# A change to a kernel

A Trainium2 kernel in raw Bass. Each change is traced through the code before it is run; then its result is given, and at the end why.

## The inputs

From the reference program:

~~~python
kernel_name = 'mk_cond_resid_d2_seqx_r2_c152d2'
~~~

The reference program's inputs, by name, type and shape:

~~~text
x: float32 [4, 1024, 1024]
fside_BxSx1_0: float32 [4, 1024, 1]
cond_2048: float32 [4, 1024]
L1_cond_W_emb: float32 [1024, 2048]
L1_cond_b_emb: float32 [2048]
L1_cond_g_norm: float32 [1024]
L1_cond_W_qkv: float32 [1024, 3072]
L1_cond_g_q: float32 [64]
L1_cond_g_k: float32 [64]
L1_cond_W_out: float32 [1024, 1024]
~~~

## The kernel

This version passes the check below. Parts that the changes do not touch are left out, as marked.

~~~python
from contextlib import ExitStack
import concourse.bass as bass
from concourse import mybir
F32 = mybir.dt.float32
F32R = mybir.dt.float32r
BF16 = mybir.dt.bfloat16
I32 = mybir.dt.int32
U8 = mybir.dt.uint8
ALU = mybir.AluOpType
ACT = mybir.ActivationFunctionType
AX = mybir.AxisListType.X
P = 128
LOWEST = -3.4028234663852886e38
SIGN = -2147483648
def wait(e, sem, value):
    if not isinstance(value, int) or value > 0:
        e.wait_ge(sem, value)
def wait_apart(e, sem, value, passed):
    e.wait_ge(sem, value)
    if not isinstance(value, int):
        e.sem_inc(passed, 1)
def cond_block(nc, x, s_in, cond, w_emb, b_emb, g_norm, w_qkv, g_q, g_k, w_out, out, ctx):
    B, N, D = x.shape
    T = N // P
    KT = D // P
    DH = g_q.shape[0]
    HEADS = D // DH
    PAIRS = HEADS // 2
    TOPK = 10240
    STEPS = 32
    UNROLL = 8
    WARM = 12
    EPS = 1e-6
    HALF = N // 2
    CHUNK = T * N // 4
    NC = B * KT
    assert T == 8 and KT == 8 and PAIRS == 8 and HALF == 512 and DH == 64
    def sem(name):
        return ctx.enter_context(nc.semaphore(name))
    def sb(name, shape, dt=F32):
        return ctx.enter_context(nc.sbuf_tensor(name, shape, dt))
    keys = sb("keys", [P, T, N])
    wh = sb("wh", [P, KT, 3, P], F32R)
    pt = sb("pt", [P, 2, N])
    stage = sb("stage", [P, 4, P], F32R)
    sq = sb("sq", [P, 4, DH])
    qkn = sb("qkn", [P, 2, 4, DH])
    otok = sb("otok", [P, T, P])
    ostg = sb("ostg", [P, N])
    trash = sb("trash", [P, CHUNK], U8)
# ... lines 51 to 71 left out
    flip2 = sb("flip2", [P, 2], I32)
    thr_f = thr.bitcast(F32)
    inner = ExitStack()
    xn = inner.enter_context(nc.sbuf_tensor("xn", [P, 2, KT, N], F32R))
    wl = inner.enter_context(nc.sbuf_tensor("wl", [P, KT, 3, P], F32R))
    v2 = inner.enter_context(nc.sbuf_tensor("v2", [P, 2, T, 2, DH + 1], F32))
    heads_t = inner.enter_context(nc.sbuf_tensor("heads_t", [DH + 1, N], F32))
    sB0 = inner.enter_context(nc.sbuf_tensor("sB0", [P, 4, N], F32R))
    sA0 = inner.enter_context(nc.sbuf_tensor("sA0", [P, 4, N], F32R))
    sB1 = inner.enter_context(nc.sbuf_tensor("sB1", [P, 4, N], F32R))
    sA1 = inner.enter_context(nc.sbuf_tensor("sA1", [P, 4, N], F32R))
    inner.close()
    sA, sB = [sA0, sA1], [sB0, sB1]
    wemb_v = sb("wemb", [P, KT, 2 * N])
    wf = sb("wf", [P, KT, 3, P])
    oTt = sb("oTt", [P, 2, KT, P])
    sb("v2_rest", [P, 2 * T * 2 * (DH + 1) - 2 * N])
    xtmp = sb("xtmp", [P, 2, HALF])
    wo = sb("wo", [P, KT, N])
    xin = sb("xin", [P, 2, N])
    xr = sb("xr", [P, 4, N])
# ... lines 93 to 96 left out
    w_full, w_high, w_low = (a[:].rearrange("p k s c -> p (k s c)") for a in (wf, wh, wl))
    tb = eqm
    mask = xr[:].rearrange("p a n -> p (a n)").bitcast(BF16)
    ones = stage[:].rearrange("p a n -> p (a n)").bitcast(BF16)[:, 0:HALF]
    mask_cuts = [0, 3072, 5632, 7168, T * N]
    cond_rows = pt[0:B, :, :]
    xres, yout = pt[:, 0, :], pt[:, 1, :]
    pst = ctx.enter_context(nc.psum_tensor("pst", [P, 4, HALF], F32))
    ppv = ctx.enter_context(nc.psum_tensor("ppv", [P, 2, HALF], F32))
    pax = ctx.enter_context(nc.psum_tensor("pax", [P, 2, HALF], F32))
    paxr = pax[:].bitcast(F32R)
    d_par, d_wemb, d_gqk, d_s, d_tb, d_w, d_wo = (
        sem(n) for n in ("d_par", "d_wemb", "d_gqk", "d_s", "d_tb", "d_w", "d_wo"))
# ... lines 110 to 115 left out
        sem(n) for n in ("c_pool", "c_cst", "c_par", "c_parT", "c_cnd", "c_rows", "c_cndT"))
    k_max, k_key, k_exp, k_diag = sem("k_max"), sem("k_key"), sem("k_exp"), sem("k_diag")
    passed = sem("passed")
    y_mask, y_sum, y_up = sem("y_mask"), sem("y_sum"), sem("y_up")
    z_init, z_cnt, z_sum, z_tot, z_up = (sem(n) for n in ("z_init", "z_cnt", "z_sum", "z_tot", "z_up"))
    f_dve, f_tri, f_x1, f_sq, f_rs, f_xr, f_xt, f_ev = (
        sem(n) for n in ("f_dve", "f_tri", "f_x1", "f_sq", "f_rs", "f_xr", "f_xt", "f_ev"))
    a_qkv, a_sq, a_v, a_ss, a_rs, a_hi, a_lo, a_tr, a_ev, a_row, a_g, a_qk = (
        sem(n) for n in ("a_qkv", "a_sq", "a_v", "a_ss", "a_rs", "a_hi", "a_lo", "a_tr", "a_ev", "a_row", "a_g", "a_qk"))
    m_s, m_mx, m_cb, m_row, m_ev = (sem(n) for n in ("m_s", "m_mx", "m_cb", "m_row", "m_ev"))
    t_st, t_ex, t_pv, t_mv, t_tk, t_rl, t_on, t_ot, t_oe = (
        sem(n) for n in ("t_st", "t_ex", "t_pv", "t_mv", "t_tk", "t_rl", "t_on", "t_ot", "t_oe"))
    o_wi, o_mm, o_add = sem("o_wi"), sem("o_mm"), sem("o_add")
    d_ost = sem("d_ost")
    d_oin = [sem(f"d_oin{t}") for t in range(2)]
    w_h, w_l, f_lo, c_one = (sem(n) for n in ("w_h", "w_l", "f_lo", "c_one"))
    oT_scr = nc.dram_tensor("oT_scr", [D, N], F32, kind="Internal").ap()
    oT_pairs = oT_scr.rearrange("(i p) n -> p i n", p=P)
    x_v = x.rearrange("b (p t) n -> b p t n", t=T)
    out_v = out.rearrange("b (p t) n -> b p t n", t=T)
    wqkv_v = w_qkv.rearrange("(k p) (s i c) -> p k s i c", p=P, s=3, i=PAIRS)
    def qkv_bank(alone, t):
        return ppv[:, 0, :] if alone and t % 2 else pax[:, 0, :]
    def max_banks(alone, j):
        return ppv if alone and (j + j // T) % 2 else pax
    def heads_of(k, t):
        return ostg[:, t * P:(t + 1) * P] if k == KT - 1 else oTt[:, t % 2, k, :]
    CST = 2
    class Sync:
        def __init__(self, e):
            self.e = e
        def setup(self):
# ... lines 148 to 153 left out
            e.dma_start(gqk[:, 0, :], g_q.partition_broadcast(P)).then_inc(d_gqk, 16)
            e.dma_start(gqk[:, 1, :], g_k.partition_broadcast(P)).then_inc(d_gqk, 16)
            e.dma_start(wemb_v[:], w_emb.rearrange("(k p) n -> p k n", p=P)).then_inc(d_wemb, 16)
            self.load_w(0)
            e.sem_inc(d_ost, 16)
        def load_keys(self, b):
            e = self.e
            for t in range(T):
                e.dma_start(keys[:, t, :], x_v[b, :, t, :]).then_inc(d_key[t], 16)
                if t == 0:
                    e.dma_start(tb[:], cond[b, :].partition_broadcast(P)).then_inc(d_tb, 16)
        def load_w(self, i):
            for s in range(3):
                self.e.dma_start(wf[:, :, s, :], wqkv_v[:, :, s, i, :]).then_inc(d_w, 16)
        def search_alone(self, b):
            pass
        def x_tile(self, b, t):
            self.e.dma_start(xin[:, t % 2, :], x_v[b, :, t, :]).then_inc(d_xin[t % 2], 16)
# ... lines 172 to 202 left out
                            self.residual(ob, t + 1, c)
                    if t + 2 < T:
                        self.heads_tile(ob, t + 2)
        def heads_tile(self, b, t):
            e = self.e
            if t > 1:
                e.wait_ge(o_mm, 2 * T * b + 2 * (t - 1))
            e.dma_start(oTt[:, t % 2, 0:KT - 1, :],
                        oT_pairs[:, 0:KT - 1, t * P:(t + 1) * P]).then_inc(d_oin[t % 2], 16)
        def residual(self, b, t, c):
            self.e.dma_start(xres[:, c * HALF:(c + 1) * HALF],
                             out_v[b, :, t, c * HALF:(c + 1) * HALF]).then_inc(d_res[c], 16)
        def prep_alone(self, b, kb):
            e = self.e
            if kb is not None:
                e.wait_ge(f_xr, T * (b + 1))
                self.load_keys(kb)
            e.wait_ge(a_qkv, T * (PAIRS * b + 1))
            self.load_w(1)
        def pair(self, b, i, par, search, prep, first):
            e, gp = self.e, PAIRS * b + i
            if not first:
                for h in range(2):
                    e.wait_ge(t_oe, 2 * (gp - 1) + h + 1)
                    e.dma_start(oT_pairs[:, i - 1, h * HALF:(h + 1) * HALF],
                                ostg[:, h * HALF:(h + 1) * HALF]).then_inc(d_ost, 16)
            if prep:
                wait_apart(e, a_qkv, T * (gp + 2), passed)
                self.load_w((i + 2) % PAIRS)
            else:
                e.wait_ge(t_pv, CST + 2 * T * gp)
                e.dma_start(wo[:], w_out.rearrange("(k p) n -> p k n", p=P)).then_inc(d_wo, 16)
        def finish(self):
            for c in range(2):
                self.e.wait_ge(d_y[c], 16 * T * B)
                self.e.wait_ge(d_x1[c], 16 * T // 2 * B)
    class Pool:
        def __init__(self, e):
            self.e = e
        def setup(self):
# ... lines 243 to 255 left out
            e.wait_ge(a_g, 1)
            for t in range(T):
                self.keys_tile(0, t)
            self.split_w(0)
        def split_w(self, n):
            e = self.e
            for c in range(3):
                cols = slice(c * N, (c + 1) * N)
                e.wait_ge(w_h, 3 * n + c + 1)
                e.tensor_tensor(w_low[:, cols], w_full[:, cols], w_high[:, cols].bitcast(F32),
                                ALU.subtract).then_inc(w_l, 1)
        def keys_tile(self, b, t):
            e, k = self.e, T * b + t
            wait_apart(e, k_key, 3 * k + 3, passed)
            e.affine_select(out=keys[:, t, :], in_=keys[:, t, :], compare_op=ALU.not_equal, fill=LOWEST,
                            base=t, pattern=[[-1, N]], channel_multiplier=T).then_inc(k_diag, 1)
            wait_apart(e, k_diag, k + 1, passed)
        def search_alone(self, b):
            pass
        def boundary(self, ob, fb):
# ... lines 276 to 278 left out
            for t in range(T):
# ... lines 280 to 284 left out
                if t % 4 == 3:
                    for k in range(KT):
                        m = 2 * KT * fb + KT * (t // 4) + k
                        cols = slice(t // 4 * HALF, (t // 4 + 1) * HALF)
                        e.wait_ge(f_ev, m + 1)
                        e.tensor_tensor(xn[:, 1, k, cols], xtmp[:, k % 2, :], xn[:, 0, k, cols].bitcast(F32),
                                        ALU.subtract).then_inc(f_lo, 1)
        def prep_tile(self, gp, t):
            e, u = self.e, T * gp + t
            cols = slice(4 * (t % 2), 4 * (t % 2) + 4)
            st, qk = stage, qkn[:, t % 2]
            wait_apart(e, a_ss, u + 1, passed)
            e.tensor_scalar(rs[:, cols], ss[:, cols], 1.0 / DH, EPS, ALU.mult, ALU.add).then_inc(a_rs, 1)
            e.wait_ge(a_rs, 4 * u + 1)
            e.tensor_tensor(rs[:, cols], rs[:, cols], half4[:], ALU.pow).then_inc(a_rs, 1)
            wait_apart(e, a_qk, u + 1, passed)
            e.wait_ge(a_rs, 4 * u + 2)
            e.tensor_tensor(qk, qk, rs[:, cols].unsqueeze(2).broadcast_to([P, 4, DH]), ALU.mult).then_inc(a_rs, 1)
            e.wait_ge(a_rs, 4 * u + 3)
            e.tensor_tensor(qk[:, 0:2, :], qk[:, 0:2, :], gain_qk[:].unsqueeze(1).broadcast_to([P, 2, DH]),
                            ALU.mult).then_inc(a_rs, 1)
            if not isinstance(u, int) or u > 0:
                wait_apart(e, a_tr, u, passed)
            wait_apart(e, a_rs, 4 * u + 4, passed)
            e.tensor_copy(st[:, 0:2, 0:DH], qk[:, 0:2, :])
            e.tensor_copy(st[:, 2:4, DH:P], qk[:, 2:4, :]).then_inc(a_hi, 1)
        def prep_rows(self, gp, par, tiles):
            e = self.e
            wait_apart(e, a_qkv, T * gp + 1, passed)
            wait_apart(e, a_hi, tiles, passed)
            wait_apart(e, w_l, 3 * (gp + 1), passed)
            e.memset(sA[par][DH:DH + 1, 0:2, :].bitcast(F32), 0.0).then_inc(a_row, 1)
            e.memset(sA[par][DH:DH + 1, 2:4, :].bitcast(F32), -1.0).then_inc(a_row, 1)
            wait_apart(e, a_row, 2 * (gp + 1), passed)
        def prep_alone(self, b, kb):
            gp = PAIRS * b
            for t in range(T):
                self.prep_tile(gp, t)
                if t == 0:
                    e = self.e
                    wait_apart(e, a_qkv, T * gp + 1, passed)
                    e.memset(v2[:, :, :, :, DH:DH + 1], 1.0).then_inc(c_one, 1)
                    wait_apart(e, c_one, b + 1, passed)
                    self.prep_rows(gp, 0, T * gp + 1)
                if kb is not None and t > 0:
                    self.keys_tile(kb, t - 1)
            if kb is not None:
                self.keys_tile(kb, T - 1)
            self.split_w(gp + 1)
        def pair(self, b, i, par, search, prep, first):
            e, gp = self.e, PAIRS * b + i
            if prep:
                self.prep_rows(gp + 1, 1 - par, T * (gp + 1))
            else:
                wait_apart(e, d_wo, 16 * (b + 1), passed)
                for k in range(KT):
                    cols = slice(k * P, (k + 1) * P)
                    w = e.tensor_tensor(wo[:, k, cols], wo[:, k, cols], ident, ALU.add)
                w.then_inc(o_wi, 1)
            for t in range(T):
                if prep:
                    self.prep_tile(gp + 1, t)
            if prep:
                self.split_w(gp + 2)
        def finish(self):
            pass
    class Scalar:
        def __init__(self, e):
            self.e = e
        def setup(self):
# ... lines 355 to 358 left out
            e.activation(carry[:], half4[:, 0:1], ACT.Copy).then_inc(t_ex, CST)
            e.wait_ge(c_par, 1)
            e.activation(paramsT[:], pax[:, 0, 0:NC + 24], ACT.Copy).then_inc(c_parT, 1)
            for c in range(3):
                self.split_w(0, c)
        def split_w(self, n, c):
            e, cols = self.e, slice(c * N, (c + 1) * N)
            e.wait_ge(d_w, 48 * (n + 1))
            e.activation(w_high[:, cols], w_full[:, cols], ACT.Copy).then_inc(w_h, 1)
        def keys_tile(self, b, t):
            e, k = self.e, T * b + t
            e.wait_ge(k_max, 2 * k + 2)
            e.activation(keys[:, t, :], keys[:, t, :], ACT.Exp, bias=knm[:, t:t + 1],
                         accum_out=kz[:, t:t + 1]).then_inc(k_exp, 1)
        def search_alone(self, b):
            pass
        def boundary(self, ob, fb):
# ... lines 376 to 379 left out
            if fb is not None:
                for g in range(2):
# ... lines 382 to 395 left out
                    for k in range(KT):
                        m = 2 * KT * fb + KT * g + k
                        wait_apart(e, f_xt, m + 1, passed)
                        e.activation(xn[:, 0, k, g * HALF:(g + 1) * HALF], ppv[:, k % 2, :], ACT.Identity,
                                     scale=gain[:, k, bass.ds(fb, 1)], bias=gain[:, KT + k, bass.ds(fb, 1)])
                        if not isinstance(m, int) or m > 1:
                            wait_apart(e, f_lo, m - 1, passed)
                        e.activation(xtmp[:, k % 2, :], ppv[:, k % 2, :], ACT.Identity,
                                     scale=gain[:, k, bass.ds(fb, 1)],
                                     bias=gain[:, KT + k, bass.ds(fb, 1)]).then_inc(f_ev, 1)
            if ob is not None:
# ... lines 407 to 413 left out
        def prep_tile(self, gp, par, t, alone=False, z=None):
            e, u = self.e, T * gp + t
            bank = qkv_bank(alone, t)
            e.wait_ge(a_qkv, u + 1)
            if z is not None:
                self.search_tot(z)
            wait(e, a_ss, u)
            e.activation(sq[:].rearrange("p h d -> p (h d)"), bank[:, 0:4 * DH], ACT.Square).then_inc(a_sq, 1)
            wait(e, a_lo, u - 1)
            e.activation(qkn[:, t % 2].rearrange("p h d -> p (h d)"), bank[:, 0:4 * DH], ACT.Copy).then_inc(a_qk, 1)
            e.activation(v2[:, par, t, :, 0:DH], bank[:, 4 * DH:6 * DH].rearrange("p (h d) -> p h d", h=2),
                         ACT.Copy).then_inc(a_v, 1)
        def stack_tile(self, gp, par, t):
            e, u = self.e, T * gp + t
            e.wait_ge(a_tr, u + 1)
            src = pax[:, 1, :].rearrange("p (h c) -> p h c", h=4)
            cols = slice(t * P, (t + 1) * P)
            e.activation(sB[par][:, :, cols], src, ACT.Copy)
            e.activation(sA[par][0:DH, 2:4, cols], src[DH:P, 2:4, :], ACT.Copy)
            e.activation(sA[par][0:DH, 0:2, cols], src[0:DH, 0:2, :], ACT.Copy).then_inc(a_ev, 1)
        def max_row(self, gp, par, hh):
            e = self.e
            e.wait_ge(m_row, 2 * gp + hh + 1)
            e.activation(sA[par][DH:DH + 1, hh, :], pax[DH:DH + 1, :, :].rearrange("p a b -> p (a b)"),
                         ACT.Copy).then_inc(m_ev, 1)
        def exp(self, gp, hh, kt):
            e, w = self.e, T * (2 * gp + hh) + kt
            e.wait_ge(t_st, w + 1)
            e.wait_ge(t_pv, CST + w - 1)
            e.activation(pt[:, kt % 2, :], pst[:, 2 * (kt % 2):2 * (kt % 2) + 2, :].rearrange("p a b -> p (a b)"),
                         ACT.Exp, scale=DH ** -0.5).then_inc(t_ex, 1)
        def out_move(self, gp, hh):
            e, g = self.e, 2 * gp + hh
            e.wait_ge(t_pv, CST + T * (g + 1))
            e.activation(heads_t[:], ppv[0:DH + 1, :, :].rearrange("p a b -> p (a b)"), ACT.Copy).then_inc(t_mv, 1)
        def out_rows(self, gp, h, stored):
            e = self.e
            wait_apart(e, t_ot, 2 * gp + h + 1, passed)
            if stored is not None:
                e.wait_ge(d_ost, 32 * stored + 16)
            e.activation(ostg[:, h * HALF:(h + 1) * HALF], pax[:, 1, :], ACT.Copy).then_inc(t_oe, 1)
        def prep_alone(self, b, kb):
            gp = PAIRS * b
            for t in range(T):
                self.prep_tile(gp, 0, t, True)
                if kb is not None:
                    self.keys_tile(kb, t)
                if t > 1:
                    self.stack_tile(gp, 0, t - 2)
            self.stack_tile(gp, 0, T - 2)
            self.stack_tile(gp, 0, T - 1)
            for c in range(3):
                self.split_w(gp + 1, c)
            self.max_row(gp, 0, 0)
        def pair(self, b, i, par, search, prep, first):
            gp = PAIRS * b + i
            self.exp(gp, 0, 0)
            self.max_row(gp, par, 1)
            for t in range(T):
                if t < T - 1:
                    self.exp(gp, 0, t + 1)
                else:
                    self.exp(gp, 1, 0)
                    self.out_move(gp, 0)
                if t == 0 and not first:
                    self.out_rows(gp - 1, 0, (PAIRS - 1) * b + i - 1)
                if prep:
                    if t > 1:
                        self.stack_tile(gp + 1, 1 - par, t - 2)
                    self.prep_tile(gp + 1, 1 - par, t, z=step_before(b, i, t) if search else None)
                elif search and t in (0, 4):
                    self.search_tot(step_before(b, i, t // 2))
                if t == 0 and not first:
                    self.out_rows(gp - 1, 1, None)
            for t in range(T):
                if t < T - 1:
                    self.exp(gp, 1, t + 1)
                if search and not prep and t in (0, 4, 7):
                    self.search_tot(STEPS * b + 4 * i + {0: 1, 4: 2, 7: 3}[t])
                if prep and t < 2:
                    self.stack_tile(gp + 1, 1 - par, T - 2 + t)
                if prep and t == T // 2:
                    self.max_row(gp + 1, 1 - par, 0)
                if prep and t in (3, 5, 6):
                    self.split_w(gp + 2, (3, 5, 6).index(t))
            self.out_move(gp, 1)
        def finish(self):
            pass
    class Vector:
        def __init__(self, e):
            self.e = e
# ... lines 505 to 673 left out
        def row_max(self, gp, j, alone=False):
# ... lines 675 to 693 left out
        def prep_alone(self, b, kb):
            gp = PAIRS * b
            for t in range(T):
                if kb is not None:
                    self.keys_first(kb, t)
                self.prep_sums(gp, t)
                if t > 0:
                    self.prep_split(gp, t - 1)
                if kb is not None and t > 0:
                    self.keys_last(kb, t - 1)
            self.prep_split(gp, T - 1)
            if kb is not None:
                self.keys_last(kb, T - 1)
            for j in range(2 * T):
                self.row_max(gp, j, True)
        def pair(self, b, i, par, search, prep, first):
            gp = PAIRS * b + i
            if search and first:
                self.search_init(b + 1)
            z = STEPS * b + 4 * i
            for t in range(T):
                before = step_before(b, i, t) if search else None
                if prep:
                    self.prep_sums(gp + 1, t)
                    if t == T - 1:
                        self.normalise(gp, 0)
                    if t > 0:
                        self.prep_split(gp + 1, t - 1)
                    if before is not None:
                        self.search_update(before)
                    if search:
                        self.search_count(z + t // 2, 2 * (t % 2))
                    if t == T - 1:
                        self.prep_split(gp + 1, t)
                    if search:
                        self.search_count(z + t // 2, 2 * (t % 2) + 1)
                else:
                    if t == T // 2:
                        self.normalise(gp, 0)
                    if before is not None:
                        self.search_update(before)
                    if search:
                        self.search_count(z + t // 2, 2 * (t % 2))
                        self.search_count(z + t // 2, 2 * (t % 2) + 1)
            if search and not prep:
                self.search_update(z + 3)
            if prep:
                for j in range(2 * T):
                    self.row_max(gp + 1, j)
            self.normalise(gp, 1)
        def finish(self):
            pass
    class Tensor:
        def __init__(self, e):
            self.e = e
# ... lines 749 to 829 left out
            i.then_inc(o_mm, 1)
        def prep_tile(self, gp, t, alone=False, z=None):
            e, u = self.e, T * gp + t
            if t == 0:
                e.wait_ge(w_l, 3 * (gp + 1))
            elif t > 1 or not alone:
                e.wait_ge(a_v, u - 1 if alone else u)
            for k in range(KT):
                for m, (a, w) in enumerate(((0, wh), (0, wl), (1, wh))):
                    i = e.matmul(qkv_bank(alone, t)[:, 0:6 * DH], xn[:, a, k, t * P:(t + 1) * P],
                                 w[:, k, :, :].rearrange("p s c -> p (s c)"), start=(k == 0 and m == 0),
                                 stop=(k == KT - 1 and m == 2))
            i.then_inc(a_qkv, 1)
            if z is not None:
                self.search_sum(z)
        def search_sum(self, z):
            e = self.e
            e.wait_ge(z_cnt, CST + 4 * z + 4)
            e.matmul(pax[:, 0, 6 * DH:6 * DH + 4], allp[:], cnt[:, 0:4], start=True, stop=True).then_inc(z_sum, 1)
        def transpose_tile(self, gp, t):
            e, u = self.e, T * gp + t
            e.wait_ge(a_lo, u + 1)
            if t > 0:
                e.wait_ge(a_ev, u)
            for h in range(4):
                i = e.transpose(paxr[:, 1, h * P:(h + 1) * P], stage[:, h, :], identr[:])
            i.then_inc(a_tr, 1)
        def score_max(self, gp, par, j, alone=False):
# ... lines 858 to 871 left out
        def max_row(self, gp, hh):
            e = self.e
            e.wait_ge(m_cb, 2 * gp + hh + 1)
            for q in range(T):
                i = e.matmul(pax[0:DH + 1, q // 4, (q % 4) * P:(q % 4 + 1) * P], mz[:, hh, q:q + DH + 1],
                             identr[:], start=True, stop=True)
            i.then_inc(m_row, 1)
        def scores(self, gp, par, hh, kt):
            e, w = self.e, T * (2 * gp + hh) + kt
            if kt == 0:
                e.wait_ge(m_ev, 2 * gp + hh + 1)
            e.wait_ge(t_ex, CST + w - 1)
            for m, (op, k) in enumerate(((sA[par], DH + 1), (sB[par], P))):
                for c in range(2):
                    i = e.matmul(pst[:, 2 * (kt % 2) + c, :], op[0:k, 2 + hh, kt * P:(kt + 1) * P],
                                 op[0:k, hh, c * HALF:(c + 1) * HALF], start=(m == 0), stop=(m == 1),
                                 skip_group_check=True)
            i.then_inc(t_st, 1)
        def values(self, gp, par, hh, kt, between=None, first=None):
            e, w = self.e, T * (2 * gp + hh) + kt
            if kt == 0:
                if first is not None:
                    e.wait_ge(c_one, first)
                e.wait_ge(t_on, CST + 2 * gp + hh)
            e.wait_ge(t_ex, CST + w + 1)
            for c in range(2):
                i = e.matmul(ppv[0:DH + 1, c, :], v2[:, par, kt, hh, :], pt[:, kt % 2, c * HALF:(c + 1) * HALF],
                             start=(kt == 0), stop=(kt == T - 1))
                if c == 0 and between is not None:
                    between()
            i.then_inc(t_pv, 1)
        def out_tokens(self, gp, hh):
            e, g = self.e, 2 * gp + hh
# ... lines 905 to 919 left out
        def prep_alone(self, b, kb):
            e, gp = self.e, PAIRS * b
            wait(e, t_oe, 2 * gp)
            e.wait_ge(f_lo, 2 * KT * (b + 1))
            if isinstance(gp, int) and gp == 0:
                e.wait_ge(c_cndT, 2)
                e.wait_ge(d_gqk, 32)
            for t in range(T):
                self.prep_tile(gp, t, True)
                if t > 1:
                    self.transpose_tile(gp, t - 2)
            self.transpose_tile(gp, T - 2)
            self.transpose_tile(gp, T - 1)
            for j in range(2 * T):
                self.score_max(gp, 0, j, True)
                if j == T:
                    self.max_row(gp, 0)
        def pair(self, b, i, par, search, prep, first):
            e, gp = self.e, PAIRS * b + i
            self.scores(gp, par, 0, 0)
            if not first:
                self.out_tokens(gp - 1, 1)
            self.max_row(gp, 1)
            for t in range(T):
                if t < T - 1:
                    self.scores(gp, par, 0, t + 1)
                else:
                    self.scores(gp, par, 1, 0)
                self.values(gp, par, 0, t, first=b + 1 if first and t == 0 else None)
                if t == 0:
                    e.wait_ge(m_ev, 2 * gp + 2)
                    if not first:
                        self.out_rows(gp - 1, 0)
                if prep and t > 1:
                    if t == 2 and not first:
                        e.wait_ge(t_oe, 2 * gp)
                    self.transpose_tile(gp + 1, t - 2)
                if prep:
                    self.prep_tile(gp + 1, t, z=step_before(b, i, t) if search else None)
                elif search and t in (0, 4):
                    self.search_sum(step_before(b, i, t // 2))
                if t == 0 and not first:
                    self.out_rows(gp - 1, 1)
            gaps = ["row" if n == 9 else (n if n < 8 else n - 2 if n > 9 else None)
                    for n in range(3 * T - 6)] if prep else [None] * (3 * T - 6)
            def fill():
                what = gaps.pop(0)
                if what == "row":
                    self.max_row(gp + 1, 0)
                elif what is not None:
                    self.score_max(gp + 1, 1 - par, what)
            self.out_tokens(gp, 0)
            self.scores(gp, par, 1, 1)
            if prep:
                self.transpose_tile(gp + 1, T - 2)
            self.scores(gp, par, 1, 2)
            self.values(gp, par, 1, 0)
            if search and not prep:
                self.search_sum(STEPS * b + 4 * i + 1)
            if prep:
                self.transpose_tile(gp + 1, T - 1)
            self.values(gp, par, 1, 1)
            fill()
            for t in range(2, T):
                if t < T - 1:
                    self.scores(gp, par, 1, t + 1)
                    fill()
                self.values(gp, par, 1, t, fill)
                fill()
                if search and not prep and t in (4, 7):
                    self.search_sum(STEPS * b + 4 * i + {4: 2, 7: 3}[t])
        def finish(self):
            pass
    F_STEPS = 8 + 4 * T
    def step_before(b, i, t):
        if t % 2 or (isinstance(i, int) and i == 0 and t == 0):
            return None
        return STEPS * b + 4 * i + t // 2 - 1
# ... lines 998 to 1014 left out
        def _(e):
            program(Sync(e))
# ... lines 1017 to 1028 left out
NAMES = ["x", "fside_BxSx1_0", "cond_2048", "L1_cond_W_emb", "L1_cond_b_emb", "L1_cond_g_norm",
         "L1_cond_W_qkv", "L1_cond_g_q", "L1_cond_g_k", "L1_cond_W_out"]
def kernel(**inputs):
# ... lines 1032 to 1036 left out
    for name in NAMES:
        a = np.ascontiguousarray(inputs[name])
        arrays[f"in_{name}"] = a
        args.append(nc.dram_tensor(f"in_{name}", a.shape, mybir.dt.from_np(a.dtype), kind="ExternalInput").ap())
    args.append(nc.dram_tensor("out_x", arrays["in_x"].shape, F32, kind="ExternalOutput").ap())
# ... lines 1042 to 1046 left out
~~~

## The check

Each version is built for the chip and then run in the instruction-level simulator with its race detector on. The run must end, and the outputs must be finite and agree with the reference within bounds. A version can fail by a data race, a semaphore race, a deadlock, NaN or inf, wrong values, a read of memory that it has not written, or a refusal by the build. The simulator fills memory that was never written with NaN and refuses most reads of bytes that still belong to an earlier tile.

## Change 1, to the kernel above

~~~diff
--- before.py
+++ after.py
@@ -41,10 +41,9 @@
         return ctx.enter_context(nc.sbuf_tensor(name, shape, dt))
     keys = sb("keys", [P, T, N])
     wh = sb("wh", [P, KT, 3, P], F32R)
-    pt = sb("pt", [P, 2, N])
     stage = sb("stage", [P, 4, P], F32R)
     sq = sb("sq", [P, 4, DH])
-    qkn = sb("qkn", [P, 2, 4, DH])
+    qkn = sb("qkn", [P, 2, 6, DH])
     otok = sb("otok", [P, T, P])
     ostg = sb("ostg", [P, N])
     trash = sb("trash", [P, CHUNK], U8)
@@ -72,21 +71,31 @@
     flip2 = sb("flip2", [P, 2], I32)
     thr_f = thr.bitcast(F32)
     inner = ExitStack()
-    xn = inner.enter_context(nc.sbuf_tensor("xn", [P, 2, KT, N], F32R))
+    xh = inner.enter_context(nc.sbuf_tensor("xh", [P, KT, N], F32R))
+    xl = inner.enter_context(nc.sbuf_tensor("xl", [P, 3, KT, P], F32R))
+    vh = inner.enter_context(nc.sbuf_tensor("vh", [P, 2, T, 2, DH + 1], F32R))
+    vl = inner.enter_context(nc.sbuf_tensor("vl", [P, 2, T, 2, DH], F32R))
+    ph = inner.enter_context(nc.sbuf_tensor("ph", [P, 2, N], F32R))
+    heads_t = inner.enter_context(nc.sbuf_tensor("heads_t", [DH + 1, N], F32))
     wl = inner.enter_context(nc.sbuf_tensor("wl", [P, KT, 3, P], F32R))
-    v2 = inner.enter_context(nc.sbuf_tensor("v2", [P, 2, T, 2, DH + 1], F32))
-    heads_t = inner.enter_context(nc.sbuf_tensor("heads_t", [DH + 1, N], F32))
+    pl = inner.enter_context(nc.sbuf_tensor("pl", [P, 2, N], F32R))
     sB0 = inner.enter_context(nc.sbuf_tensor("sB0", [P, 4, N], F32R))
     sA0 = inner.enter_context(nc.sbuf_tensor("sA0", [P, 4, N], F32R))
     sB1 = inner.enter_context(nc.sbuf_tensor("sB1", [P, 4, N], F32R))
     sA1 = inner.enter_context(nc.sbuf_tensor("sA1", [P, 4, N], F32R))
     inner.close()
+    inner = ExitStack()
+    inner.enter_context(nc.sbuf_tensor("below_v", [P, KT * N + 3 * N], F32))
+    oTt = inner.enter_context(nc.sbuf_tensor("oTt", [P, 2, KT, P], F32))
+    inner.enter_context(nc.sbuf_tensor("above_v", [P, 2 * T * 2 * (2 * DH + 1) - 32], F32))
+    xlo = inner.enter_context(nc.sbuf_tensor("xlo", [P, 4, HALF], F32R))
+    inner.close()
     sA, sB = [sA0, sA1], [sB0, sB1]
     wemb_v = sb("wemb", [P, KT, 2 * N])
+    sb("spare", [P, 32])
+    xtmp = sb("xtmp", [P, 4, HALF])
     wf = sb("wf", [P, KT, 3, P])
-    oTt = sb("oTt", [P, 2, KT, P])
-    sb("v2_rest", [P, 2 * T * 2 * (DH + 1) - 2 * N])
-    xtmp = sb("xtmp", [P, 2, HALF])
+    pf = sb("pf", [P, 2, N])
     wo = sb("wo", [P, KT, N])
     xin = sb("xin", [P, 2, N])
     xr = sb("xr", [P, 4, N])
@@ -99,8 +108,8 @@
     mask = xr[:].rearrange("p a n -> p (a n)").bitcast(BF16)
     ones = stage[:].rearrange("p a n -> p (a n)").bitcast(BF16)[:, 0:HALF]
     mask_cuts = [0, 3072, 5632, 7168, T * N]
-    cond_rows = pt[0:B, :, :]
-    xres, yout = pt[:, 0, :], pt[:, 1, :]
+    cond_rows = pf[0:B, :, :]
+    xres, yout = pf[:, 0, :], pf[:, 1, :]
     pst = ctx.enter_context(nc.psum_tensor("pst", [P, 4, HALF], F32))
     ppv = ctx.enter_context(nc.psum_tensor("ppv", [P, 2, HALF], F32))
     pax = ctx.enter_context(nc.psum_tensor("pax", [P, 2, HALF], F32))
@@ -120,16 +129,22 @@
     z_init, z_cnt, z_sum, z_tot, z_up = (sem(n) for n in ("z_init", "z_cnt", "z_sum", "z_tot", "z_up"))
     f_dve, f_tri, f_x1, f_sq, f_rs, f_xr, f_xt, f_ev = (
         sem(n) for n in ("f_dve", "f_tri", "f_x1", "f_sq", "f_rs", "f_xr", "f_xt", "f_ev"))
-    a_qkv, a_sq, a_v, a_ss, a_rs, a_hi, a_lo, a_tr, a_ev, a_row, a_g, a_qk = (
-        sem(n) for n in ("a_qkv", "a_sq", "a_v", "a_ss", "a_rs", "a_hi", "a_lo", "a_tr", "a_ev", "a_row", "a_g", "a_qk"))
+    a_qkv, a_sq, a_vh, a_vs, a_ss, a_rs, a_hi, a_lo, a_tr, a_ev, a_row, a_g, a_qk = (
+        sem(n) for n in ("a_qkv", "a_sq", "a_vh", "a_vs", "a_ss", "a_rs", "a_hi", "a_lo", "a_tr", "a_ev", "a_row",
+                         "a_g", "a_qk"))
     m_s, m_mx, m_cb, m_row, m_ev = (sem(n) for n in ("m_s", "m_mx", "m_cb", "m_row", "m_ev"))
-    t_st, t_ex, t_pv, t_mv, t_tk, t_rl, t_on, t_ot, t_oe = (
-        sem(n) for n in ("t_st", "t_ex", "t_pv", "t_mv", "t_tk", "t_rl", "t_on", "t_ot", "t_oe"))
+    t_st, t_eh, t_ex, t_lo, t_pv, t_mv, t_tk, t_rl, t_on, t_ot, t_oe = (
+        sem(n) for n in ("t_st", "t_eh", "t_ex", "t_lo", "t_pv", "t_mv", "t_tk", "t_rl", "t_on", "t_ot", "t_oe"))
     o_wi, o_mm, o_add = sem("o_wi"), sem("o_mm"), sem("o_add")
     d_ost = sem("d_ost")
     d_oin = [sem(f"d_oin{t}") for t in range(2)]
     w_h, w_l, f_lo, c_one = (sem(n) for n in ("w_h", "w_l", "f_lo", "c_one"))
+    d_wst, d_w2, d_xst = sem("d_wst"), sem("d_w2"), sem("d_xst")
+    d_xl = [sem(f"d_xl{r}") for r in range(3)]
     oT_scr = nc.dram_tensor("oT_scr", [D, N], F32, kind="Internal").ap()
+    xl_scr = nc.dram_tensor("xl_scr", [T, P, KT * P], F32, kind="Internal").ap()
+    xl_parts = xl_scr.rearrange("t p (k c) -> p t k c", k=KT)
+    w_scr = nc.dram_tensor("w_scr", [PAIRS, P, 2, KT * 3 * P], F32, kind="Internal").ap()
     oT_pairs = oT_scr.rearrange("(i p) n -> p i n", p=P)
     x_v = x.rearrange("b (p t) n -> b p t n", t=T)
     out_v = out.rearrange("b (p t) n -> b p t n", t=T)
@@ -141,6 +156,7 @@
     def heads_of(k, t):
         return ostg[:, t * P:(t + 1) * P] if k == KT - 1 else oTt[:, t % 2, k, :]
     CST = 2
+    SPLIT_ORDER = [*range(1, PAIRS), 0]
     class Sync:
         def __init__(self, e):
             self.e = e
@@ -154,8 +170,14 @@
             e.dma_start(gqk[:, 0, :], g_q.partition_broadcast(P)).then_inc(d_gqk, 16)
             e.dma_start(gqk[:, 1, :], g_k.partition_broadcast(P)).then_inc(d_gqk, 16)
             e.dma_start(wemb_v[:], w_emb.rearrange("(k p) n -> p k n", p=P)).then_inc(d_wemb, 16)
-            self.load_w(0)
             e.sem_inc(d_ost, 16)
+            for m, i in enumerate(SPLIT_ORDER):
+                wait(e, d_wst, 32 * m)
+                for c in range(3):
+                    e.dma_start(wf[:, :, c, :], wqkv_v[:, :, c, i, :]).then_inc(d_w, 16)
+                e.wait_ge(w_l, 3 * (m + 1))
+                e.dma_start(w_scr[i, :, 0, :], w_high.bitcast(F32)).then_inc(d_wst, 16)
+                e.dma_start(w_scr[i, :, 1, :], w_low.bitcast(F32)).then_inc(d_wst, 16)
         def load_keys(self, b):
             e = self.e
             for t in range(T):
@@ -163,8 +185,19 @@
                 if t == 0:
                     e.dma_start(tb[:], cond[b, :].partition_broadcast(P)).then_inc(d_tb, 16)
         def load_w(self, i):
-            for s in range(3):
-                self.e.dma_start(wf[:, :, s, :], wqkv_v[:, :, s, i, :]).then_inc(d_w, 16)
+            self.e.dma_start(w_high.bitcast(F32), w_scr[i, :, 0, :]).then_inc(d_w2, 16)
+            self.e.dma_start(w_low.bitcast(F32), w_scr[i, :, 1, :]).then_inc(d_w2, 16)
+        def load_xl(self, gp, t):
+            e, u = self.e, T * gp + t
+            wait(e, a_qkv, u - 2)
+            e.dma_start(xl[:, u % 3].rearrange("p k c -> p (k c)").bitcast(F32), xl_scr[t]).then_inc(d_xl[u % 3], 16)
+        def store_xl(self, b, g):
+            e = self.e
+            for k in range(KT):
+                m = 2 * KT * b + KT * g + k
+                e.wait_ge(f_lo, m + 1)
+                e.dma_start(xl_parts[:, 4 * g:4 * g + 4, k, :],
+                            xlo[:, k % 4, :].bitcast(F32).rearrange("p (t c) -> p t c", t=4)).then_inc(d_xst, 16)
         def search_alone(self, b):
             pass
         def x_tile(self, b, t):
@@ -203,6 +236,8 @@
                             self.residual(ob, t + 1, c)
                     if t + 2 < T:
                         self.heads_tile(ob, t + 2)
+                if fb is not None and t % 4 == 3:
+                    self.store_xl(fb, t // 4)
         def heads_tile(self, b, t):
             e = self.e
             if t > 1:
@@ -213,21 +248,30 @@
             self.e.dma_start(xres[:, c * HALF:(c + 1) * HALF],
                              out_v[b, :, t, c * HALF:(c + 1) * HALF]).then_inc(d_res[c], 16)
         def prep_alone(self, b, kb):
-            e = self.e
-            if kb is not None:
-                e.wait_ge(f_xr, T * (b + 1))
-                self.load_keys(kb)
-            e.wait_ge(a_qkv, T * (PAIRS * b + 1))
+            e, gp = self.e, PAIRS * b
+            for t in range(T):
+                if t % 4 == 0:
+                    e.wait_ge(d_xst, 16 * (2 * KT * b + KT * (t // 4 + 1)))
+                self.load_xl(gp, t)
+                if t == 2 and kb is not None:
+                    e.wait_ge(f_xr, T * (b + 1))
+                    self.load_keys(kb)
+            e.wait_ge(a_qkv, T * (gp + 1))
             self.load_w(1)
         def pair(self, b, i, par, search, prep, first):
             e, gp = self.e, PAIRS * b + i
+            if prep:
+                for t in range(3):
+                    self.load_xl(gp + 1, t)
             if not first:
                 for h in range(2):
                     e.wait_ge(t_oe, 2 * (gp - 1) + h + 1)
                     e.dma_start(oT_pairs[:, i - 1, h * HALF:(h + 1) * HALF],
                                 ostg[:, h * HALF:(h + 1) * HALF]).then_inc(d_ost, 16)
             if prep:
-                wait_apart(e, a_qkv, T * (gp + 2), passed)
+                for t in range(3, T):
+                    self.load_xl(gp + 1, t)
+                e.wait_ge(a_qkv, T * (gp + 2))
                 self.load_w((i + 2) % PAIRS)
             else:
                 e.wait_ge(t_pv, CST + 2 * T * gp)
@@ -256,7 +300,9 @@
             e.wait_ge(a_g, 1)
             for t in range(T):
                 self.keys_tile(0, t)
-            self.split_w(0)
+            e.sem_inc(t_lo, CST)
+            for m in range(PAIRS):
+                self.split_w(m)
         def split_w(self, n):
             e = self.e
             for c in range(3):
@@ -287,12 +333,12 @@
                         m = 2 * KT * fb + KT * (t // 4) + k
                         cols = slice(t // 4 * HALF, (t // 4 + 1) * HALF)
                         e.wait_ge(f_ev, m + 1)
-                        e.tensor_tensor(xn[:, 1, k, cols], xtmp[:, k % 2, :], xn[:, 0, k, cols].bitcast(F32),
+                        e.tensor_tensor(xlo[:, k % 4, :], xtmp[:, k % 4, :], xh[:, k, cols].bitcast(F32),
                                         ALU.subtract).then_inc(f_lo, 1)
-        def prep_tile(self, gp, t):
+        def prep_tile(self, gp, par, t):
             e, u = self.e, T * gp + t
             cols = slice(4 * (t % 2), 4 * (t % 2) + 4)
-            st, qk = stage, qkn[:, t % 2]
+            st, qk, v = stage, qkn[:, t % 2, 0:4], qkn[:, t % 2, 4:6]
             wait_apart(e, a_ss, u + 1, passed)
             e.tensor_scalar(rs[:, cols], ss[:, cols], 1.0 / DH, EPS, ALU.mult, ALU.add).then_inc(a_rs, 1)
             e.wait_ge(a_rs, 4 * u + 1)
@@ -308,44 +354,52 @@
             wait_apart(e, a_rs, 4 * u + 4, passed)
             e.tensor_copy(st[:, 0:2, 0:DH], qk[:, 0:2, :])
             e.tensor_copy(st[:, 2:4, DH:P], qk[:, 2:4, :]).then_inc(a_hi, 1)
+            e.tensor_copy(vh[:, par, t, :, 0:DH], v).then_inc(a_vh, 1)
+            e.wait_ge(a_vh, u + 1)
+            e.tensor_tensor(vl[:, par, t], v, vh[:, par, t, :, 0:DH].bitcast(F32), ALU.subtract).then_inc(a_vs, 1)
+        def low(self, gp, hh, kt):
+            e, w = self.e, T * (2 * gp + hh) + kt
+            e.wait_ge(t_ex, CST + w + 1)
+            e.tensor_tensor(pl[:, kt % 2, :], pf[:, kt % 2, :], ph[:, kt % 2, :].bitcast(F32),
+                            ALU.subtract).then_inc(t_lo, 1)
         def prep_rows(self, gp, par, tiles):
             e = self.e
-            wait_apart(e, a_qkv, T * gp + 1, passed)
-            wait_apart(e, a_hi, tiles, passed)
-            wait_apart(e, w_l, 3 * (gp + 1), passed)
+            e.wait_ge(a_qkv, T * gp + 1)
+            e.wait_ge(a_vs, tiles)
             e.memset(sA[par][DH:DH + 1, 0:2, :].bitcast(F32), 0.0).then_inc(a_row, 1)
             e.memset(sA[par][DH:DH + 1, 2:4, :].bitcast(F32), -1.0).then_inc(a_row, 1)
             wait_apart(e, a_row, 2 * (gp + 1), passed)
         def prep_alone(self, b, kb):
             gp = PAIRS * b
             for t in range(T):
-                self.prep_tile(gp, t)
+                self.prep_tile(gp, 0, t)
                 if t == 0:
                     e = self.e
-                    wait_apart(e, a_qkv, T * gp + 1, passed)
-                    e.memset(v2[:, :, :, :, DH:DH + 1], 1.0).then_inc(c_one, 1)
+                    ones_col = vh[:].bitcast(F32).rearrange("p a t h d -> p (a t h) d")[:, :, DH:DH + 1]
+                    e.memset(ones_col, 1.0).then_inc(c_one, 1)
                     wait_apart(e, c_one, b + 1, passed)
                     self.prep_rows(gp, 0, T * gp + 1)
                 if kb is not None and t > 0:
                     self.keys_tile(kb, t - 1)
             if kb is not None:
                 self.keys_tile(kb, T - 1)
-            self.split_w(gp + 1)
         def pair(self, b, i, par, search, prep, first):
             e, gp = self.e, PAIRS * b + i
-            if prep:
-                self.prep_rows(gp + 1, 1 - par, T * (gp + 1))
-            else:
-                wait_apart(e, d_wo, 16 * (b + 1), passed)
+            self.low(gp, 0, 0)
+            for t in range(T):
+                self.low(gp, (t + 1) // T, (t + 1) % T)
+                if prep:
+                    self.prep_tile(gp + 1, 1 - par, t)
+                    if t == 1:
+                        self.prep_rows(gp + 1, 1 - par, T * (gp + 1) + 2)
+            if not prep:
+                e.wait_ge(d_wo, 16 * (b + 1))
                 for k in range(KT):
                     cols = slice(k * P, (k + 1) * P)
                     w = e.tensor_tensor(wo[:, k, cols], wo[:, k, cols], ident, ALU.add)
                 w.then_inc(o_wi, 1)
-            for t in range(T):
-                if prep:
-                    self.prep_tile(gp + 1, t)
-            if prep:
-                self.split_w(gp + 2)
+            for t in range(1, T):
+                self.low(gp, 1, t)
         def finish(self):
             pass
     class Scalar:
@@ -359,11 +413,13 @@
             e.activation(carry[:], half4[:, 0:1], ACT.Copy).then_inc(t_ex, CST)
             e.wait_ge(c_par, 1)
             e.activation(paramsT[:], pax[:, 0, 0:NC + 24], ACT.Copy).then_inc(c_parT, 1)
-            for c in range(3):
-                self.split_w(0, c)
+            for m in range(PAIRS):
+                for c in range(3):
+                    self.split_w(m, c)
         def split_w(self, n, c):
             e, cols = self.e, slice(c * N, (c + 1) * N)
             e.wait_ge(d_w, 48 * (n + 1))
+            wait(e, d_wst, 32 * n)
             e.activation(w_high[:, cols], w_full[:, cols], ACT.Copy).then_inc(w_h, 1)
         def keys_tile(self, b, t):
             e, k = self.e, T * b + t
@@ -396,11 +452,10 @@
                     for k in range(KT):
                         m = 2 * KT * fb + KT * g + k
                         wait_apart(e, f_xt, m + 1, passed)
-                        e.activation(xn[:, 0, k, g * HALF:(g + 1) * HALF], ppv[:, k % 2, :], ACT.Identity,
+                        e.activation(xh[:, k, g * HALF:(g + 1) * HALF], ppv[:, k % 2, :], ACT.Identity,
                                      scale=gain[:, k, bass.ds(fb, 1)], bias=gain[:, KT + k, bass.ds(fb, 1)])
-                        if not isinstance(m, int) or m > 1:
-                            wait_apart(e, f_lo, m - 1, passed)
-                        e.activation(xtmp[:, k % 2, :], ppv[:, k % 2, :], ACT.Identity,
+                        wait(e, d_xst, 16 * (m - 3))
+                        e.activation(xtmp[:, k % 4, :], ppv[:, k % 2, :], ACT.Identity,
                                      scale=gain[:, k, bass.ds(fb, 1)],
                                      bias=gain[:, KT + k, bass.ds(fb, 1)]).then_inc(f_ev, 1)
             if ob is not None:
@@ -420,9 +475,8 @@
             wait(e, a_ss, u)
             e.activation(sq[:].rearrange("p h d -> p (h d)"), bank[:, 0:4 * DH], ACT.Square).then_inc(a_sq, 1)
             wait(e, a_lo, u - 1)
-            e.activation(qkn[:, t % 2].rearrange("p h d -> p (h d)"), bank[:, 0:4 * DH], ACT.Copy).then_inc(a_qk, 1)
-            e.activation(v2[:, par, t, :, 0:DH], bank[:, 4 * DH:6 * DH].rearrange("p (h d) -> p h d", h=2),
-                         ACT.Copy).then_inc(a_v, 1)
+            wait(e, a_vs, u - 1)
+            e.activation(qkn[:, t % 2].rearrange("p h d -> p (h d)"), bank[:, 0:6 * DH], ACT.Copy).then_inc(a_qk, 1)
         def stack_tile(self, gp, par, t):
             e, u = self.e, T * gp + t
             e.wait_ge(a_tr, u + 1)
@@ -440,8 +494,9 @@
             e, w = self.e, T * (2 * gp + hh) + kt
             e.wait_ge(t_st, w + 1)
             e.wait_ge(t_pv, CST + w - 1)
-            e.activation(pt[:, kt % 2, :], pst[:, 2 * (kt % 2):2 * (kt % 2) + 2, :].rearrange("p a b -> p (a b)"),
-                         ACT.Exp, scale=DH ** -0.5).then_inc(t_ex, 1)
+            src = pst[:, 2 * (kt % 2):2 * (kt % 2) + 2, :].rearrange("p a b -> p (a b)")
+            e.activation(ph[:, kt % 2, :], src, ACT.Exp, scale=DH ** -0.5).then_inc(t_eh, 1)
+            e.activation(pf[:, kt % 2, :], src, ACT.Exp, scale=DH ** -0.5).then_inc(t_ex, 1)
         def out_move(self, gp, hh):
             e, g = self.e, 2 * gp + hh
             e.wait_ge(t_pv, CST + T * (g + 1))
@@ -462,8 +517,6 @@
                     self.stack_tile(gp, 0, t - 2)
             self.stack_tile(gp, 0, T - 2)
             self.stack_tile(gp, 0, T - 1)
-            for c in range(3):
-                self.split_w(gp + 1, c)
             self.max_row(gp, 0, 0)
         def pair(self, b, i, par, search, prep, first):
             gp = PAIRS * b + i
@@ -494,8 +547,6 @@
                     self.stack_tile(gp + 1, 1 - par, T - 2 + t)
                 if prep and t == T // 2:
                     self.max_row(gp + 1, 1 - par, 0)
-                if prep and t in (3, 5, 6):
-                    self.split_w(gp + 2, (3, 5, 6).index(t))
             self.out_move(gp, 1)
         def finish(self):
             pass
@@ -830,13 +881,18 @@
             i.then_inc(o_mm, 1)
         def prep_tile(self, gp, t, alone=False, z=None):
             e, u = self.e, T * gp + t
-            if t == 0:
-                e.wait_ge(w_l, 3 * (gp + 1))
+            if t == 0 and gp == 0:
+                e.wait_ge(w_l, 3 * PAIRS)
+            elif t == 0:
+                e.wait_ge(d_w2, 32 * gp)
             elif t > 1 or not alone:
-                e.wait_ge(a_v, u - 1 if alone else u)
-            for k in range(KT):
-                for m, (a, w) in enumerate(((0, wh), (0, wl), (1, wh))):
-                    i = e.matmul(qkv_bank(alone, t)[:, 0:6 * DH], xn[:, a, k, t * P:(t + 1) * P],
+                e.wait_ge(a_qk, u - 1 if alone else u)
+            for m, (a, w) in enumerate(((xh[:, :, t * P:(t + 1) * P], wh), (xh[:, :, t * P:(t + 1) * P], wl),
+                                        (xl[:, u % 3], wh))):
+                if m == 2:
+                    e.wait_ge(d_xl[u % 3], 16 * (u // 3 + 1))
+                for k in range(KT):
+                    i = e.matmul(qkv_bank(alone, t)[:, 0:6 * DH], a[:, k, :],
                                  w[:, k, :, :].rearrange("p s c -> p (s c)"), start=(k == 0 and m == 0),
                                  stop=(k == KT - 1 and m == 2))
             i.then_inc(a_qkv, 1)
@@ -893,12 +949,21 @@
                 if first is not None:
                     e.wait_ge(c_one, first)
                 e.wait_ge(t_on, CST + 2 * gp + hh)
-            e.wait_ge(t_ex, CST + w + 1)
+            if kt == 0:
+                e.wait_ge(a_vs, T * (gp + 1))
+            e.wait_ge(t_eh, w + 1)
             for c in range(2):
-                i = e.matmul(ppv[0:DH + 1, c, :], v2[:, par, kt, hh, :], pt[:, kt % 2, c * HALF:(c + 1) * HALF],
-                             start=(kt == 0), stop=(kt == T - 1))
-                if c == 0 and between is not None:
-                    between()
+                e.matmul(ppv[0:DH + 1, c, :], vh[:, par, kt, hh, :], ph[:, kt % 2, c * HALF:(c + 1) * HALF],
+                         start=(kt == 0), stop=False, skip_group_check=True)
+            for c in range(2):
+                e.matmul(ppv[0:DH, c, :], vl[:, par, kt, hh, :], ph[:, kt % 2, c * HALF:(c + 1) * HALF],
+                         start=False, stop=False, skip_group_check=True)
+            if between is not None:
+                between()
+            e.wait_ge(t_lo, CST + w + 1)
+            for c in range(2):
+                i = e.matmul(ppv[0:DH + 1, c, :], vh[:, par, kt, hh, :], pl[:, kt % 2, c * HALF:(c + 1) * HALF],
+                             start=False, stop=(kt == T - 1), skip_group_check=True)
             i.then_inc(t_pv, 1)
         def out_tokens(self, gp, hh):
             e, g = self.e, 2 * gp + hh
@@ -920,7 +985,7 @@
         def prep_alone(self, b, kb):
             e, gp = self.e, PAIRS * b
             wait(e, t_oe, 2 * gp)
-            e.wait_ge(f_lo, 2 * KT * (b + 1))
+            e.wait_ge(f_ev, 2 * KT * (b + 1))
             if isinstance(gp, int) and gp == 0:
                 e.wait_ge(c_cndT, 2)
                 e.wait_ge(d_gqk, 32)
@@ -960,8 +1025,7 @@
                     self.search_sum(step_before(b, i, t // 2))
                 if t == 0 and not first:
                     self.out_rows(gp - 1, 1)
-            gaps = ["row" if n == 9 else (n if n < 8 else n - 2 if n > 9 else None)
-                    for n in range(3 * T - 6)] if prep else [None] * (3 * T - 6)
+            gaps = [None, *range(T), None, "row", *range(T, 2 * T), None] if prep else [None] * (3 * T - 4)
             def fill():
                 what = gaps.pop(0)
                 if what == "row":
@@ -972,22 +1036,18 @@
             self.scores(gp, par, 1, 1)
             if prep:
                 self.transpose_tile(gp + 1, T - 2)
-            self.scores(gp, par, 1, 2)
-            self.values(gp, par, 1, 0)
-            if search and not prep:
-                self.search_sum(STEPS * b + 4 * i + 1)
-            if prep:
-                self.transpose_tile(gp + 1, T - 1)
-            self.values(gp, par, 1, 1)
-            fill()
-            for t in range(2, T):
-                if t < T - 1:
-                    self.scores(gp, par, 1, t + 1)
+            for t in range(T):
+                self.values(gp, par, 1, t, fill if t > 0 else None)
+                if t == 0 and prep:
+                    self.transpose_tile(gp + 1, T - 1)
+                if t + 2 < T:
+                    self.scores(gp, par, 1, t + 2)
+                if t > 0:
                     fill()
-                self.values(gp, par, 1, t, fill)
-                fill()
-                if search and not prep and t in (4, 7):
-                    self.search_sum(STEPS * b + 4 * i + {4: 2, 7: 3}[t])
+                if t > 1:
+                    fill()
+                if search and not prep and t in (0, 4, 7):
+                    self.search_sum(STEPS * b + 4 * i + {0: 1, 4: 2, 7: 3}[t])
         def finish(self):
             pass
     F_STEPS = 8 + 4 * T
~~~

### Trace

1. Diff, hunk by hunk.
 - `pt` goes; `qkn` grows to six heads.
 - The first `inner` scope becomes `xh, xl, vh, vl, ph, heads_t, wl, pl, sB0, sA0, sB1, sA1`. A second scope is `below_v, oTt, above_v, xlo`. The outer list is `wemb, spare, xtmp` (four slots), `wf, pf, wo, xin, xr`.
 - `cond_rows`, `xres` and `yout` move to `pf`.
 - Semaphores: `a_v` goes; `a_vh`, `a_vs`, `t_eh`, `t_lo`, `d_wst`, `d_w2`, `d_xst`, `d_xl` come. DRAM scratch `xl_scr` and `w_scr` come.
 - Sync: eight weight splits in setup, `load_w` from `w_scr`, `load_xl`, `store_xl`.
 - Pool: setup splits, the residual into `xlo`, V high and low parts, `low`, moved `prep_rows`.
 - Scalar: eight splits, `xh` and four-slot `xtmp`, a six-head copy, two exponentials.
 - Tensor: new waits, `xl` operand, three value products, a new `gaps` list and second-half loop.

2. Layout, in 4-byte words per partition from the common base; with T = KT = 8, N = 1024, DH = 64.
 - First scope: `xh` 0 to 8192; `xl` (3·8·128 = 3072) to 11264; `vh` (32·65 = 2080) to 13344; `vl` (2048) to 15392; `ph` to 17440; `heads_t` to 18464; `wl` to 21536; `pl` to 23584; `sB0` from 23584.
 - Outer list: `wemb` 0 to 16384; `spare` to 16416; `xtmp` (4·512) to 18464; `wf` to 21536; `pf` to 23584; `wo` from 23584.
 - `wf` covers `wl` exactly, and `pf` covers `pl` exactly. Those two aliases serve in-place subtraction.

3. Second scope: `below_v` is `KT * N + 3 * N` = 11264. `oTt` is 11264 to 13312. `above_v` is 32·129 − 32 = 4096, so it ends at 17408. `xlo` is then 17408 to 19456.
 Compared with step 2, `xlo` covers the last 32 words of `ph`, all of `heads_t`, the last 1056 words of `xtmp` and the first 992 words of `wl`. It neither coincides with `xtmp` nor stays clear of it. Is every such pair ordered?

4. Slots in that overlap. `xtmp` slots start at 16416, 16928, 17440 and 17952. `xlo` slots start at 17408, 17920, 18432 and 18944.
 - `xlo` slot 0 (17408 to 17920) meets `xtmp` slot 1 in 32 words and slot 2 in 480.
 - `xlo` slot 1 (17920 to 18432) meets slot 2 in 32 words and slot 3 in 480.
 - `xlo` slot 2 meets slot 3 in 32 words and then enters `wl`; slot 3 lies wholly in `wl`.

5. First trips for fb = 0, g = 0. Scalar at m = 0 writes `xtmp` slot 0 and raises `f_ev` to 1. Pool then passes `e.wait_ge(f_ev, m + 1)` and writes `xlo` slot 0.
 Scalar at m = 1 and m = 2 writes slots 1 and 2. Its waits are `wait_apart(e, f_xt, m + 1, passed)` and `wait(e, d_xst, 16 * (m - 3))`. The latter has values −32 and −16, which `wait` drops.
 The removed wait on `f_lo` was the one that named Pool's progress. Nothing printed orders Pool's m = 0 write against Scalar's m = 2 write. `f_xt` is raised in left-out `features` code, so an indirect order there cannot be read off.

6. Can an order through `f_xt` save it? If Scalar's m = 2 write came after Pool's m = 0 write, `xlo` slot 0 would be overwritten in 480 words. Its store to `xl_scr` waits for `f_lo`, and Scalar at m = 2 waits for no store. The store's read and Scalar's write would then be unordered.
 If Pool's write came after Scalar's m = 2 write, Pool would destroy part of `xtmp` slot 2 before reading it at m = 2. Either way the pair is faulty. With the waits visible, it is a race across Scalar, Pool and the store DMA.

7. The `wl` part. After the last setup split, `wl` holds pair 0's low weights, and Sync issues `e.dma_start(w_scr[i, :, 1, :], w_low.bitcast(F32))` behind `w_l` = 24. Pool's m = 2 and m = 3 writes hit words 18464 onward. Pool's printed path waits for `f_ev`, not `d_wst` = 256.
 Even when ordered, the matmuls of gp 0 wait for `w_l` at 24 and read a `wl` with its first 992 words replaced. In the next batch, `load_w((i + 2) % PAIRS)` at i = 6 loads pair 0 before the following boundary overwrites it. If the run gets that far, the simulator refuses that read of `wl`; on a chip wrong values would follow.

8. `d_xst` counting. At m = 4 Scalar waits for 16, when f_lo can already be 4 and four stores can be in flight, each adding 16. The Trainium skill's DMA page says that two DMAs in flight on one semaphore can fill an intermediate count between them, before the earlier one has landed. So 16 need not mean that store 0 is complete.
 `prep_alone` repeats this: it waits for 128 at t = 0 with up to 16 stores outstanding. This is a second fault, of the semaphore kind, first met at m = 4, after the overlap at m = 1 and 2.

9. Other DMA counts. `d_wst` is waited for at 32·m before load m, when exactly 2·m stores have been issued, so it is a complete count. `d_w2` at 32·gp for gp = 1 is both loads. `d_xl[u % 3]` at 16·(u // 3 + 1) has one load per ring slot outstanding, since `load_xl` waits for `a_qkv` ≥ u − 2, the end of use u − 3. These close.

10. Value products. `ph` is written before `t_eh` w + 1, and `values` waits for it. `low` waits for `t_ex`, writes `pl` in place over `pf`, and the third product waits for `t_lo` CST + w + 1. `exp` reuses the slot after `t_pv` ≥ CST + w − 1, which is the product of w − 2. The `vl` product writes 64 of 65 rows, and its start bits come from the `vh` product with `start=(kt == 0)` in the same bank. That closes for both `ppv` banks.

11. `gaps`: 1 + 8 + 1 + 1 + 8 + 1 = 20 entries, and 3·T − 4 = 20. Pops are `fill` as `between` for t = 1 to 7 (7), after t > 0 (7), and after t > 1 (6), total 20. Closed.

12. Space. `pt` frees 2048 words, `qkn` adds 256, and the inner top rises from 38944 to 39968. The outer end rises by 1024 as well, so the total falls. The build has no new space reason to refuse.

13. Weighing. The first fault met is the shifted overlap of `xlo` and `xtmp`, touched at m = 0 to 2 of the first feature pass by Pool, Scalar and the store DMA, with the `f_lo` wait removed. The loose `d_xst` count comes at m = 4, and the spoiled `wl` shows only at a later read. A data race is forecast, with a semaphore race as the runner-up.

Verdict before the run: it fails with a data race (chance of passing: 4 in 100).

### Result

The version failed with a data race.

~~~text
RaceCondition: Single-core race (core 0)
WRITE(xlo) without proper synchronization with prior op WRITE(xtmp) which is Activation instruction #47, but this WRITE is only synchronized with Activation instructions through #45.
Prior Instruction I-7345 : ACT Activation out=[dt.float32@xtmp_set+512:[[2048, 128], [1, 512]]] in=[dt.float32@ppv_set+512:[[1024, 128], [1, 512]], dt.float32@gain_set+36:[[64, 128], [1, 1]], dt.float32@gain_set+4:[[64, 128], [1, 1]], 0] func=ActivationFunctionType.Identity  update:S[f_ev]++1
Current Instruction I-1548 :  PL TensorTensor wait:S[f_ev]>=1 out=[dt.float32r@xlo_set:[[2048, 128], [1, 512]]] in=[dt.float32@xtmp_set:[[2048, 128], [1, 512]], dt.float32@xh_set:[[8192, 128], [1, 512]]] op=AluOpType.subtract  update:S[f_lo]++1
~~~

## Trying a fix

Steps 3 to 5 found it: Pool's I-1548, waiting for `f_ev` at 1, writes `xlo` slot 0 over 32 words of `xtmp+512`, written by I-7345. `above_v` must put `xlo` at 16416. Step 8's `d_xst` needs slot counts; the last `d_wst` stores get a wait.

~~~diff
--- before.py
+++ after.py
@@ -88,5 +88,5 @@
     inner.enter_context(nc.sbuf_tensor("below_v", [P, KT * N + 3 * N], F32))
     oTt = inner.enter_context(nc.sbuf_tensor("oTt", [P, 2, KT, P], F32))
-    inner.enter_context(nc.sbuf_tensor("above_v", [P, 2 * T * 2 * (2 * DH + 1) - 32], F32))
+    inner.enter_context(nc.sbuf_tensor("above_v", [P, 2 * T * 2 * (2 * DH + 1) - N], F32))
     xlo = inner.enter_context(nc.sbuf_tensor("xlo", [P, 4, HALF], F32R))
     inner.close()
@@ -140,5 +140,6 @@
     d_oin = [sem(f"d_oin{t}") for t in range(2)]
     w_h, w_l, f_lo, c_one = (sem(n) for n in ("w_h", "w_l", "f_lo", "c_one"))
-    d_wst, d_w2, d_xst = sem("d_wst"), sem("d_w2"), sem("d_xst")
+    d_wst, d_w2 = sem("d_wst"), sem("d_w2")
+    d_xst = [sem(f"d_xst{r}") for r in range(4)]
     d_xl = [sem(f"d_xl{r}") for r in range(3)]
     oT_scr = nc.dram_tensor("oT_scr", [D, N], F32, kind="Internal").ap()
@@ -198,5 +199,5 @@
                 e.wait_ge(f_lo, m + 1)
                 e.dma_start(xl_parts[:, 4 * g:4 * g + 4, k, :],
-                            xlo[:, k % 4, :].bitcast(F32).rearrange("p (t c) -> p t c", t=4)).then_inc(d_xst, 16)
+                            xlo[:, k % 4, :].bitcast(F32).rearrange("p (t c) -> p t c", t=4)).then_inc(d_xst[k % 4], 16)
         def search_alone(self, b):
             pass
@@ -252,5 +253,6 @@
             for t in range(T):
                 if t % 4 == 0:
-                    e.wait_ge(d_xst, 16 * (2 * KT * b + KT * (t // 4 + 1)))
+                    for r in range(4):
+                        e.wait_ge(d_xst[r], 16 * (4 * b + 2 * (t // 4 + 1)))
                 self.load_xl(gp, t)
                 if t == 2 and kb is not None:
@@ -258,4 +260,5 @@
                     self.load_keys(kb)
             e.wait_ge(a_qkv, T * (gp + 1))
+            e.wait_ge(d_wst, 32 * PAIRS)
             self.load_w(1)
         def pair(self, b, i, par, search, prep, first):
@@ -455,5 +458,5 @@
                         e.activation(xh[:, k, g * HALF:(g + 1) * HALF], ppv[:, k % 2, :], ACT.Identity,
                                      scale=gain[:, k, bass.ds(fb, 1)], bias=gain[:, KT + k, bass.ds(fb, 1)])
-                        wait(e, d_xst, 16 * (m - 3))
+                        wait(e, d_xst[k % 4], 16 * (4 * fb + 2 * g + k // 4))
                         e.activation(xtmp[:, k % 4, :], ppv[:, k % 2, :], ACT.Identity,
                                      scale=gain[:, k, bass.ds(fb, 1)],
~~~

With `above_v` at 3104 words, `xlo` occupies 16416 to 18464, exactly `xtmp`, and clears `wl`. Each slot then has one store outstanding, and its next store follows the Scalar wait for the previous one, so the counts close. Waiting for `d_wst` at 256 covers the last weight stores. Three semaphores are added and the space total does not rise. The main risk is a wait in left-out boundary code, where `ph` and `oTt` meet new neighbours. Chance of passing: 72 in 100.

The patched version passed the check.

The run confirms that `xlo` laid exactly on `xtmp`, with a semaphore per slot, passes; the patched version was not run on a chip. It cures the reported overlap and gives up nothing of the change. No run tested the `d_xst` or `d_wst` hunks alone. The wait for `d_wst` at 256 is for one count that no printed wait named. The forecast's worry over left-out boundary code was a guess, and no fault showed there.

## Why change 1 failed

The rule is that a write through an alias must be ordered against every other access to the bytes it touches. Where both tensors start at the same word and have slots of one size, a wait for one slot covers all the bytes written; where they are shifted, every slot touched needs its own order. The fault comes from the `- 32` in `above_v`, which moves `xlo` by 992 words. Before the change Pool wrote its residual into `xn`, apart from `xtmp`, and Scalar's wait on `f_lo` kept a slot until Pool had read it. A chip would be harmed (not run): by the code, whichever write comes second destroys 32 words of the other tile, and `xlo` also runs into 992 words of `wl`.

The trace in hindsight. The forecast was right. Steps 3 and 4 decided it. Step 5 pursued the m = 2 write; the message names the m = 1 write of slot 1, a pair that step 4 had already counted. Step 5 left open an order through `f_xt`; the message settles that it gave none for the reported pair. Step 7's spoiled `wl` and step 8's loose `d_xst` count were not reached. The second is absent from the patched version: each slot has its own semaphore, and its next store follows a wait for the previous one, so each wait is for a full count. Step 9 is right about the waits before each load, but passes over the last two stores, which raise `d_wst` to 256, a count that no printed line of the failing version names.

To carry over. When separately allocated tensors are meant to share bytes for in-place work, add up both start offsets and compare them slot by slot, because a wait for one slot does not cover the next slot that a shifted alias touches.
